# Finish phase: FFN tail moved one tile later, with the work of all five queues reordered

A Trainium2 kernel in raw Bass, reviewed for correctness before it was run.

## The reference

~~~python
import numpy as np
import jax
import jax.numpy as jnp
def _softmax(x, axis=-1):
    return jax.nn.softmax(x, axis=axis)
def _gelu(x):
    return jax.nn.gelu(x, approximate=True)
def _silu(x):
    return jax.nn.silu(x)
def _sigmoid(x):
    return jax.nn.sigmoid(x)
def _layernorm(x, axis=-1, eps=1e-05):
    m = jnp.mean(x, axis=axis, keepdims=True)
    v = jnp.var(x, axis=axis, keepdims=True)
    return (x - m) / jnp.sqrt(v + eps)
def _scatter_add(tgt, idx, src, axis=0):
    return tgt.at[idx].add(src)
def _segment_sum(src, seg, n):
    return jax.ops.segment_sum(src, seg, n)
kernel_name = 'mk_sandwich_d1_jaxref_r2_2c6d74'
def setup_inputs(seed: int=0):
    np.random.seed(seed)
    _w = jnp.asarray
    def _L0_attn_setup():
        import jax, jax.numpy as jnp
        import numpy as np
        NUM_HEADS = 16
        key = jax.random.key(seed)
        ks = jax.random.split(key, 9)
        B, S, D = (2, 1024, 1024)
        scale = 1.0 / np.sqrt(D).astype(np.float32)
        x = jax.random.normal(ks[0], (B, S, D), jnp.float32)
        wq = jax.random.normal(ks[1], (D, D), jnp.float32) * scale
        wk = jax.random.normal(ks[2], (D, D), jnp.float32) * scale
        wv = jax.random.normal(ks[3], (D, D), jnp.float32) * scale
        wo = jax.random.normal(ks[4], (D, D), jnp.float32) * scale
        bq = jax.random.normal(ks[5], (D,), jnp.float32) * 0.02
        bk = jax.random.normal(ks[6], (D,), jnp.float32) * 0.02
        bv = jax.random.normal(ks[7], (D,), jnp.float32) * 0.02
        bo = jax.random.normal(ks[8], (D,), jnp.float32) * 0.02
        return {'x': x, 'wq': wq, 'bq': bq, 'wk': wk, 'bk': bk, 'wv': wv, 'bv': bv, 'wo': wo, 'bo': bo}
    _L0_attn_in = _L0_attn_setup()
    def _L0_ffn_setup():
        import jax, jax.numpy as jnp
        import numpy as np
        B, T, D = (4, 512, 1024)
        N, S, H = (8, 8, 8)
        ETA = 1.0
        key = jax.random.key(seed)
        ks = jax.random.split(key, 9)
        return {'x': jax.random.normal(ks[0], (B, T, D), jnp.float32), 'select_weight': jax.random.normal(ks[1], (N, D, S), jnp.float32) / D, 'select_mean_diff': jax.random.normal(ks[2], (N, D), jnp.float32) / D, 'imp_center': jax.random.normal(ks[3], (N,), jnp.float32), 'imp_slope': jax.random.normal(ks[4], (N,), jnp.float32) * 5.0, 'lora_update': jax.random.normal(ks[5], (N, D, H), jnp.float32) * 0.02, 'lora_degen': jax.random.normal(ks[6], (N, D, H), jnp.float32) * 0.02, 'bias_w': jax.random.normal(ks[7], (N, D), jnp.float32) * 0.02, 'debias_w': jax.random.normal(ks[8], (N, D), jnp.float32) * 0.02}
    _L0_ffn_in = _L0_ffn_setup()
    _d = {'L0_attn_x': _L0_attn_in['x'], 'L0_attn_wq': _L0_attn_in['wq'], 'L0_attn_bq': _L0_attn_in['bq'], 'L0_attn_wk': _L0_attn_in['wk'], 'L0_attn_bk': _L0_attn_in['bk'], 'L0_attn_wv': _L0_attn_in['wv'], 'L0_attn_bv': _L0_attn_in['bv'], 'L0_attn_wo': _L0_attn_in['wo'], 'L0_attn_bo': _L0_attn_in['bo'], 'L0_ffn_select_weight': _L0_ffn_in['select_weight'], 'L0_ffn_select_mean_diff': _L0_ffn_in['select_mean_diff'], 'L0_ffn_imp_center': _L0_ffn_in['imp_center'], 'L0_ffn_imp_slope': _L0_ffn_in['imp_slope'], 'L0_ffn_lora_update': _L0_ffn_in['lora_update'], 'L0_ffn_lora_degen': _L0_ffn_in['lora_degen'], 'L0_ffn_bias_w': _L0_ffn_in['bias_w'], 'L0_ffn_debias_w': _L0_ffn_in['debias_w']}
    _x0 = _d['L0_attn_x']
    _d['L0_attn_x'] = jax.random.normal(jax.random.fold_in(jax.random.key(seed), 1), (2, 2048, 1024), dtype=_x0.dtype)
    del _x0
    return _d
def reference(L0_attn_x, L0_attn_wq, L0_attn_bq, L0_attn_wk, L0_attn_bk, L0_attn_wv, L0_attn_bv, L0_attn_wo, L0_attn_bo, L0_ffn_select_weight, L0_ffn_select_mean_diff, L0_ffn_imp_center, L0_ffn_imp_slope, L0_ffn_lora_update, L0_ffn_lora_degen, L0_ffn_bias_w, L0_ffn_debias_w):
    def _L0_attn_ref(x, wq, bq, wk, bk, wv, bv, wo, bo):
        import jax, jax.numpy as jnp
        import numpy as np
        NUM_HEADS = 16
        B, S, D = x.shape
        H = NUM_HEADS
        hd = D // H
        inv_sqrt_hd = jnp.float32(1.0 / np.sqrt(hd))
        q = (x @ wq.T + bq).reshape(B, S, H, hd)
        k = (x @ wk.T + bk).reshape(B, S, H, hd)
        v = (x @ wv.T + bv).reshape(B, S, H, hd)
        scores = jnp.einsum('bqhd,bkhd->bhqk', q, k) * inv_sqrt_hd
        causal = jnp.triu(jnp.ones((S, S), dtype=bool), k=1)
        scores = jnp.where(causal[None, None, :, :], -jnp.inf, scores)
        probs = jax.nn.softmax(scores, axis=-1)
        attn = jnp.einsum('bhqk,bkhd->bqhd', probs, v).reshape(B, S, D)
        return attn @ wo.T + bo
    def _L0_ffn_ref(x, select_weight, select_mean_diff, imp_center, imp_slope, lora_update, lora_degen, bias_w, debias_w):
        import jax, jax.numpy as jnp
        import numpy as np
        B, T, D = (4, 512, 1024)
        N, S, H = (8, 8, 8)
        ETA = 1.0
        x_diff = x[:, None, :, :] - select_mean_diff[None, :, None, :]
        x_diff = x_diff / jnp.linalg.norm(x_diff, axis=3, keepdims=True)
        cont = jnp.einsum('nds,bntd->bnts', select_weight, x_diff) ** 2
        score = cont.sum(axis=-1)
        gate = jax.nn.sigmoid(imp_slope[None, :, None] * (score - imp_center[None, :, None]))
        sel_scale = gate.max(axis=1)[..., None]
        sel_idx = gate.argmax(axis=1)
        debias = jnp.take(debias_w, sel_idx, axis=0)
        bias = jnp.take(bias_w, sel_idx, axis=0)
        upd = jnp.take(lora_update, sel_idx, axis=0)
        dgn = jnp.take(lora_degen, sel_idx, axis=0)
        x_debias = x - debias
        mod_x = jnp.einsum('btdh,btd->bth', upd, x_debias)
        degen_up = jnp.einsum('btdh,bth->btd', dgn, mod_x)
        mod_x_bias = ETA * (bias + degen_up)
        return (1.0 - sel_scale) * x + sel_scale * mod_x_bias
    x = L0_attn_x
    x = x + _layernorm(_L0_attn_ref(_layernorm(x, axis=-1), L0_attn_wq, L0_attn_bq, L0_attn_wk, L0_attn_bk, L0_attn_wv, L0_attn_bv, L0_attn_wo, L0_attn_bo), axis=-1)
    x = x + _layernorm(_L0_ffn_ref(_layernorm(x, axis=-1), L0_ffn_select_weight, L0_ffn_select_mean_diff, L0_ffn_imp_center, L0_ffn_imp_slope, L0_ffn_lora_update, L0_ffn_lora_degen, L0_ffn_bias_w, L0_ffn_debias_w), axis=-1)
    return x
_drawn_inputs = setup_inputs
def setup_inputs(seed=0):
    import zlib
    import numpy as np
    out = dict(_drawn_inputs(seed))
    spreads = {}
    factors = {'L0_attn_bq': 4.513, 'L0_attn_bk': 8.0, 'L0_ffn_debias_w': 5.239}
    for name, (base, spread) in spreads.items():
        noise = np.random.default_rng([zlib.crc32(name.encode()), seed]).standard_normal(out[name].shape)
        drawn = base * np.exp(spread * noise) if base else spread * noise
        out[name] = jnp.asarray(drawn.astype(out[name].dtype))
    for name, factor in factors.items():
        out[name] = (out[name] * factor).astype(out[name].dtype)
    return out
~~~

## The kernel before

This version passed the check below.

Parts that the change does not touch are left out, as marked.

~~~python
import math
from contextlib import ExitStack
import concourse.bass as bass
from concourse import mybir
ALU = mybir.AluOpType
ACT = mybir.ActivationFunctionType
F32 = mybir.dt.float32
F16 = mybir.dt.float16
BF16 = mybir.dt.bfloat16
AX_X = mybir.AxisListType.X
P = 128
B, S, D, H = 2, 2048, 1024, 16
HD = D // H
BH = B * H
KT = D // P
EPS = 1e-5
QT = S // P
N_EXP, N_SEL, N_LOW = 8, 8, 8
FF = N_EXP * N_SEL + N_EXP * N_LOW + N_EXP
LOWS = N_EXP * N_LOW
BIAS_HI, BIAS_LO = LOWS, LOWS + 32
X_SCALE, W_SCALE, QKV_SCALE, P_SCALE = 2.0 ** 4, 2.0 ** 8, 2.0 ** 3, 2.0 ** 8
LOG_P_SCALE = math.log(P_SCALE)
PROJ_UNSCALE = QKV_SCALE / (X_SCALE * W_SCALE)
SOFTMAX_SCALE = HD ** -0.5 / QKV_SCALE ** 2
OUT_UNSCALE = 1.0 / (QKV_SCALE * W_SCALE)
FFN_SCALE = 2.0 ** 12
DOTS_UNSCALE = 1.0 / (X_SCALE * FFN_SCALE)
PAIRS = BH // 2
HALF_PAIRS = PAIRS // B
HEADS = (slice(0, HD), slice(HD, P))
W_COLS = KT * P + P
CHUNK = 8
STEPS = []
# ... lines 35 to 37 left out
NSTEP = len(STEPS)
PER_ROUND = 3
N_ROUND = NSTEP // PER_ROUND
NTASK = 2 * NSTEP
LAG = 3
S_RING, P_RING, HL_RING, PT_RING = 3, 3, 6, 4
N_UNIT = 12
UNITS = {"start": [(m, c) for c in range(4) for m in "kqv"],
# ... lines 46 to 51 left out
KIND = {PAIRS - 1: "last", HALF_PAIRS - 2: "pre", HALF_PAIRS - 1: "turn"}
order_of = lambda p: UNITS["start" if p == 0 else KIND.get(p - 1, "mid")]
WHICH = {"q": 0, "k": 1, "v": 2}
ATOMS = {"q": KT, "k": KT, "v": 4 * KT}
STEPS_PER_UNIT = NSTEP // N_UNIT
last_step = lambda kind, m: STEPS_PER_UNIT * (1 + max(u for u, (n, c) in enumerate(UNITS[kind]) if n == m)) - 1
SPLITS = {kind: {1: "q", last_step(kind, "k") + 1: "k", last_step(kind, "v") + 1: "v"} for kind in ("mid", "pre", "turn")}
SPLITS["last"] = {}
LN_TILES = S // P
NORM_STEPS = [{3 * p + i: 5 + 7 * i for i in range(3)} for p in range(5)] + [{15: 5}] + [{}] * (PAIRS - 6)
TURN_CHUNKS = [0, 1, 3, 2]
TURN_TILES = [4 * c + i for c in TURN_CHUNKS for i in range(4)]
TURN_STEPS = {"pre": {8 + 2 * i: i for i in range(8)}, "turn": {2 * i: 8 + i for i in range(8)}}
START_AT = [4 * (u // 3) + 6 + u % 3 for u in range(N_UNIT)]
FIRST_LATE = min(u for u in range(N_UNIT) if START_AT[u] >= LN_TILES)
def units_ending(kind, i):
    return [i // STEPS_PER_UNIT] if UNITS[kind] and i >= 0 and i % STEPS_PER_UNIT == STEPS_PER_UNIT - 1 else []
def attend_phase(nc, x, w_pairs, unit_in, mask_in, xn_scratch, o_scratch, arena, fin):
    with ExitStack() as ctx:
        sb = lambda name, shape, dt: ctx.enter_context(nc.sbuf_tensor(name, shape, dt))
        psum = lambda name: ctx.enter_context(nc.psum_tensor(name, [P, 512], F32))
        sem = lambda name: ctx.enter_context(nc.semaphore(name))
# ... lines 74 to 104 left out
        s_ps = [ctx.enter_context(nc.psum_tensor(f"s_ps{i}", [P, CHUNK * P], F32)) for i in range(S_RING)]
# ... lines 106 to 278 left out
        def _(pe):
# ... lines 280 to 302 left out
            def times_v(p, i, h):
# ... lines 304 to 319 left out
                mm.then_inc(pv_done, 1)
            def project(p, u, a0, a1):
                m, c = order_of(p)[u]
                bank = bank_of(p, u)
# ... lines 324 to 348 left out
            def body(p, kind):
                for i in range(NSTEP):
# ... lines 351 to 353 left out
                    if UNITS[kind]:
                        u, part = i // STEPS_PER_UNIT, i % STEPS_PER_UNIT
                        atoms = ATOMS[UNITS[kind][u][0]] // STEPS_PER_UNIT
                        project(p + 1, u, part * atoms, (part + 1) * atoms)
                    for h in range(2):
                        times_v(p, i, h)
            pe.wait_ge(consts_loaded, 48)
            for u in range(N_UNIT):
                project(0, u, 0, ATOMS[order_of(0)[u][0]])
            pe.wait_ge(set_done, 2)
            pe.wait_ge(full_done, N_UNIT)
# ... lines 365 to 723 left out
def finish_inputs(nc, ctx, x, o_scratch, wo, b_o, ident_in, ffn_in, ffn_probe, ffn_mix, own_in, rank_in, center, slope):
    arena = ctx.enter_context(nc.sbuf_tensor("arena", [P, 2 * KT * S], F16))
# ... lines 726 to 734 left out
    fin = dict(
        arena=arena,
        ident=ctx.enter_context(nc.sbuf_tensor("ident_bc", [P, P], F32)),
# ... lines 738 to 767 left out
def finish_phase(nc, fin, out):
    with ExitStack() as ctx:
        sb = lambda name, shape, dt: ctx.enter_context(nc.sbuf_tensor(name, shape, dt))
        psum = lambda name, shape: ctx.enter_context(nc.psum_tensor(name, shape, F32))
        sem = lambda name: ctx.enter_context(nc.semaphore(name))
        ring = lambda n, name, shape, dt: [sb(f"{name}{i}", shape, dt) for i in range(n)]
        NT = B * QT
        HALF = 512
        halves = [slice(0, HALF), slice(HALF, D)]
        SEL, LOW, DIF = slice(0, 64), slice(64, 128), slice(128, 136)
        DIST_SCALE = X_SCALE ** 2 / D
        OT, XIN, X1, X2, SC = 3, 3, 5, 4, 4
        ident, w_hi, w_lo, bo_row = fin["ident"], fin["w_hi"], fin["w_lo"], fin["bo_row"]
        ffn_w, probe, own, rank = fin["ffn_w"], fin["probe"], fin["own"], fin["rank"]
        center_row, slope_row = fin["center_row"], fin["slope_row"]
        ones = sb("ones", [2 * N_EXP, P], F32)
        own_dots = sb("own_dots", [2 * N_EXP, FF], F32)
        offsets = sb("offsets", [P, FF], F32)
        minus_half = sb("minus_half_c", [P, 1], F32)
        ot = ring(OT, "ot", [P, 2 * KT, P], F16)
        x_in = ring(XIN, "x_in_c", [P, D], F32)
        attn = ring(2, "attn", [P, D], F32)
        x1 = ring(X1, "x1_", [P, D], F32)
        x2 = ring(X2, "x2_", [P, D], F32)
        x2_hl = ring(2, "x2_hl", [P, 2 * D], F16)
        x2t = ring(2, "x2t", [P, 2 * KT, P], F16)
        square = sb("square", [P, D], F32)
        mixed = ring(2, "mixed", [P, D], F32)
        y = ring(2, "y", [P, D], F32)
        result = ring(2, "result", [P, D], F32)
        stats = sb("stats_c", [P, 2, 6], F32)
        attn_sum, attn_var, attn_rstd = (ring(SC, n, [P, 1], F32) for n in ("attn_sum", "attn_var", "attn_rstd"))
        moments = ring(SC, "moments_c", [P, 2], F32)
        x1_var, neg_mean, x1_rstd, shift, part2, norm2 = (
            ring(SC, n, [P, 1], F32) for n in ("x1_var", "neg_mean", "x1_rstd", "shift", "part2", "norm2"))
        y_sum, y_var, y_rstd = (ring(SC, n, [P, 1], F32) for n in ("y_sum", "y_var", "y_rstd"))
        dots = sb("dots", [P, 2 * 64], F32)
        dots2 = sb("dots2", [P, 64], F32)
        select = sb("select", [P, 10, N_EXP], F32)
        sel_scale = ring(2, "sel_scale", [P, 1], F32)
        sel_out = ring(2, "sel_out", [P, 1], F32)
        sel_rest = ring(2, "sel_rest", [P, 1], F32)
        top_rank = sb("top_rank", [P, 1], F32)
        ident16 = sb("ident16_c", [P, P], F16)
        low_rank = sb("low_rank", [P, LOWS], F32)
        mix = sb("mix", [P, 2 * P], F16)
        mix_t = sb("mix_t", [P, 2 * P], F16)
        proj_ps = [[psum(f"proj_ps{i}{h}", [P, HALF]) for h in range(2)] for i in range(2)]
        ffn_ps = [psum(f"ffn_ps{i}", [P, HALF]) for i in range(2)]
        dots_ps = psum("dots_ps", [P, FF])
        mix_ps = psum("mix_ps", [P, 2 * P])
        set_done = sem("set_done_c")
        fill_done = sem("fill_done")
        own_ps_done = sem("own_ps_done")
        own_done = sem("own_done")
        offsets_ps_done = sem("offsets_ps_done")
        offsets_done = sem("offsets_done")
        x_loaded = [sem(f"x_loaded_c{i}") for i in range(XIN)]
        ot_loaded = [sem(f"ot_loaded{i}") for i in range(OT)]
        proj_done = sem("proj_done")
        attn_done = sem("attn_done")
        attn_sum_done = sem("attn_sum_done")
        attn_var_done = sem("attn_var_done")
        attn_rstd_done = sem("attn_rstd_done")
        x1_done = sem("x1_done")
        stats_done = sem("stats_done_c")
        moments_done = sem("moments_done_c")
        x1_var_done = sem("x1_var_done")
        x1_rstd_done = sem("x1_rstd_done")
        shift_done = sem("shift_done")
        part2_done = sem("part2_done")
        norm2_done = sem("norm2_done")
        x2_done = sem("x2_done")
        x2_hi_done = sem("x2_hi_done")
        x2_lo_done = sem("x2_lo_done")
        x2t_loaded = [sem(f"x2t_loaded{i}") for i in range(2)]
        dots_ps_done = sem("dots_ps_done")
        dots_read = sem("dots_read")
        gate_step = sem("gate_step")
        logit_done = sem("logit_done")
        gate_exp_done = sem("gate_exp_done")
        mix_done = sem("mix_done")
        mix_ps_done = sem("mix_ps_done")
        mix_t_done = sem("mix_t_done")
        ffn_done = sem("ffn_done")
        mixed_done = sem("mixed_done")
        y_done = sem("y_done")
        y_sum_done = sem("y_sum_done")
        y_var_done = sem("y_var_done")
        y_rstd_done = sem("y_rstd_done")
        result_done = sem("result_done")
        stored = [sem(f"stored{i}") for i in range(2)]
        x_view, o_view = fin["x_view"], fin["o_view"]
        out_view = out.rearrange("(b t p) d -> b t p d", b=B, t=QT)
        def steps(step):
            for m in range(NT + 4):
                step(m, lambda d: 0 <= m + d < NT)
        block = ctx.enter_context(nc.Block())
        @block.sync
        def _(sp):
            def load_x(m):
                if m >= XIN:
                    sp.wait_ge(x1_done, m - XIN + 1)
                sp.dma_start(x_in[m % XIN][:], x_view[m // QT, m % QT]).then_inc(x_loaded[m % XIN], 16)
            def load_o(m):
                if m >= OT:
                    sp.wait_ge(proj_done, 2 * (m - OT) + 2)
                sp.dma_start_transpose(ot[m % OT][:], o_view[m // QT, m % QT]).then_inc(ot_loaded[m % OT], 16)
            def transpose_x2(m):
                sp.wait_ge(x2_lo_done, m + 1)
                if m >= 2:
                    sp.wait_ge(dots_ps_done, m - 1)
                sp.dma_start_transpose(x2t[m % 2][:], x2_hl[m % 2][:]).then_inc(x2t_loaded[m % 2], 16)
            def store(m):
                sp.wait_ge(result_done, m + 1)
                sp.dma_start(out_view[m // QT, m % QT], result[m % 2][:]).then_inc(stored[m % 2], 16)
            def step(m, has):
                if has(1):
                    load_x(m + 1)
                if has(2):
                    load_o(m + 2)
                if has(-1):
                    transpose_x2(m - 1)
                if has(-3):
                    store(m - 3)
            load_o(0)
            load_x(0)
            load_o(1)
            steps(step)
            for i in range(2):
                sp.wait_ge(stored[i], 16 * (NT // 2))
        @block.tensor
        def _(pe):
            def project(m, h):
                if h == 0:
                    pe.wait_ge(ot_loaded[m % OT], 16 * (m // OT + 1))
                if m >= 2:
                    pe.wait_ge(attn_done, 2 * (m - 2) + 1 + h)
                for k in range(KT):
                    hi, lo = ot[m % OT][:, k, :], ot[m % OT][:, KT + k, :]
                    ps = proj_ps[m % 2][h]
                    nc.tensor.matmul(ps[:], lo, w_hi[:, k, halves[h]], start=(k == 0), stop=False)
                    nc.tensor.matmul(ps[:], hi, w_lo[:, k, halves[h]], start=False, stop=False)
                    mm = nc.tensor.matmul(ps[:], hi, w_hi[:, k, halves[h]], start=False, stop=(k == KT - 1))
                mm.then_inc(proj_done, 1)
            def ffn_dots(m):
                pe.wait_ge(x2t_loaded[m % 2], 16 * (m // 2 + 1))
                if m == 0:
                    pe.wait_ge(offsets_done, 2)
                else:
                    pe.wait_ge(dots_read, m)
                for k in range(KT):
                    hi, lo = x2t[m % 2][:, k, :], x2t[m % 2][:, KT + k, :]
                    nc.tensor.matmul(dots_ps[:], lo, fin["ffn_hi"][:, k, :], start=(k == 0), stop=False)
                    nc.tensor.matmul(dots_ps[:], hi, fin["ffn_lo"][:, k, :], start=False, stop=False)
                    mm = nc.tensor.matmul(dots_ps[:], hi, fin["ffn_hi"][:, k, :], start=False, stop=(k == KT - 1))
                mm.then_inc(dots_ps_done, 1)
            def mix_transpose(m):
                pe.wait_ge(mix_done, m + 1)
                if m >= 1:
                    pe.wait_ge(mix_t_done, m)
                for i in range(2):
                    block = slice(i * P, (i + 1) * P)
                    mm = nc.tensor.matmul(mix_ps[:, block], mix[:, block], ident16[:], start=True, stop=True)
                mm.then_inc(mix_ps_done, 1)
            def ffn_mix_out(m):
                pe.wait_ge(mix_t_done, m + 1)
                for h in range(2):
                    if m >= 1:
                        pe.wait_ge(mixed_done, 2 * (m - 1) + 1 + h)
                    nc.tensor.matmul(ffn_ps[h][:], mix_t[:, 0:P], fin["mix_w1"][:, halves[h]], start=True, stop=False)
                    nc.tensor.matmul(ffn_ps[h][:], mix_t[:, P:2 * P], fin["mix_w2"][:, halves[h]], start=False,
                                     stop=True).then_inc(ffn_done, 1)
            def step(m, has):
                if has(-3):
                    mix_transpose(m - 3)
                if has(0):
                    project(m, 0)
                if m == 0:
                    for k in range(KT):
                        mm = nc.tensor.matmul(dots_ps[0:2 * N_EXP, :], probe[:, k, :], ffn_w[:, k, :], start=(k == 0),
                                              stop=(k == KT - 1))
                    mm.then_inc(own_ps_done, 1)
                if m == 1:
                    pe.wait_ge(own_done, 1)
                    nc.tensor.matmul(dots_ps[:], ones[:], own_dots[:], start=True, stop=True).then_inc(offsets_ps_done, 1)
                if has(-3):
                    ffn_mix_out(m - 3)
                if has(-2):
                    ffn_dots(m - 2)
                if has(0):
                    project(m, 1)
            pe.wait_ge(fill_done, 3)
            steps(step)
        @block.vector
        def _(dve):
            nc.vector.memset(ones[:], 1.0).then_inc(fill_done, 1)
            nc.vector.memset(mix[:], 0.0).then_inc(fill_done, 1)
            nc.vector.tensor_copy(ident16[:], ident[:]).then_inc(fill_done, 1)
            dve.wait_ge(fill_done, 3)
            def attention_out(m, h):
                dve.wait_ge(proj_done, 2 * m + 1 + h)
                if h == 0 and m >= 2:
                    dve.wait_ge(attn_sum_done, m - 1)
                    dve.wait_ge(x1_done, m - 1)
                nc.vector.scalar_tensor_tensor(attn[m % 2][:, halves[h]], proj_ps[m % 2][h][:], OUT_UNSCALE,
                                               bo_row[:, halves[h]], ALU.mult, ALU.add).then_inc(attn_done, 1)
            def residual(m):
                dve.wait_ge(attn_rstd_done, m + 1)
                dve.wait_ge(x_loaded[m % XIN], 16 * (m // XIN + 1))
                if m >= X1:
                    dve.wait_ge(result_done, m - X1 + 1)
                    dve.wait_ge(x2_done, m - X1 + 1)
                nc.vector.scalar_tensor_tensor(x1[m % X1][:], attn[m % 2][:], attn_rstd[m % SC][:], x_in[m % XIN][:],
                                               ALU.mult, ALU.add).then_inc(x1_done, 1)
            def x1_stats(m):
                dve.wait_ge(x1_done, m + 1)
                for h in range(2):
                    bn = nc.vector.bn_stats(stats[:, h, :], x1[m % X1][:, halves[h]])
                bn.then_inc(stats_done, 1)
                dve.wait_ge(stats_done, m + 1)
                if m >= SC:
                    dve.wait_ge(norm2_done, m - SC + 1)
                    dve.wait_ge(shift_done, m - SC + 1)
                nc.vector.bn_aggr(moments[m % SC][:], stats[:].rearrange("p h e -> p (h e)")).then_inc(moments_done, 1)
            GATE_STEPS = 18
            num, dist, inv, score, off, logit, gate1, gate, first, chosen = (select[:, i, :] for i in range(10))
            count = [0]
            def counted(op):
                count[0] += 1
                op.then_inc(gate_step, 1)
            def settled():
                dve.wait_ge(gate_step, count[0])
            def gate_logits(m):
                dve.wait_ge(dots_ps_done, m + 1)
                dve.wait_ge(norm2_done, m + 1)
                counted(nc.vector.scalar_tensor_tensor(dots[:], dots_ps[:, 0:128], DOTS_UNSCALE, offsets[:, 0:128],
                                                       ALU.mult, ALU.subtract))
                nc.vector.scalar_tensor_tensor(dist, dots_ps[:, DIF], -2.0 * DOTS_UNSCALE * DIST_SCALE, offsets[:, DIF],
                                               ALU.mult, ALU.add).then_inc(dots_read, 1)
                settled()
                dve.wait_ge(dots_read, m + 1)
                counted(nc.vector.scalar_tensor_tensor(dots2[:], dots[:, SEL], DIST_SCALE, dots[:, SEL], ALU.mult, ALU.mult))
                counted(nc.vector.tensor_scalar(dist, dist, norm2[m % SC][:], None, ALU.add))
                settled()
                counted(nc.vector.tensor_reduce(num, dots2[:].rearrange("p (n s) -> p n s", n=N_EXP), AX_X, ALU.add))
                counted(nc.vector.reciprocal(inv, dist))
                settled()
                counted(nc.vector.tensor_tensor(score, num, inv, ALU.mult))
                settled()
                counted(nc.vector.tensor_tensor(off, score, center_row[:], ALU.subtract))
                settled()
                nc.vector.tensor_tensor(logit, off, slope_row[:], ALU.mult).then_inc(logit_done, 1)
            def gates(m):
                dve.wait_ge(gate_exp_done, m + 1)
                counted(nc.vector.tensor_scalar(gate1, gate1, 1.0, None, ALU.add))
                settled()
                counted(nc.vector.reciprocal(gate, gate1))
                settled()
                if m >= 2:
                    dve.wait_ge(y_done, m - 1)
                    dve.wait_ge(mixed_done, 2 * m - 2)
                counted(nc.vector.tensor_reduce(sel_scale[m % 2][:], gate, AX_X, ALU.max))
                settled()
                counted(nc.vector.tensor_scalar(sel_out[m % 2][:], sel_scale[m % 2][:], 1.0 / W_SCALE, None, ALU.mult))
                counted(nc.vector.tensor_scalar(sel_rest[m % 2][:], sel_scale[m % 2][:], -1.0 / X_SCALE, 1.0 / X_SCALE,
                                                ALU.mult, ALU.add))
                counted(nc.vector.scalar_tensor_tensor(first, gate, sel_scale[m % 2][:], rank[:], ALU.is_equal, ALU.mult))
                settled()
                counted(nc.vector.tensor_reduce(top_rank[:], first, AX_X, ALU.max))
                settled()
                if m >= 1:
                    dve.wait_ge(mix_ps_done, m)
                bias_ones = mix[:, P + BIAS_HI:2 * P].rearrange("p (a n) -> p a n", a=2)[:, :, 0:N_EXP]
                counted(nc.vector.tensor_scalar(bias_ones, rank[:].unsqueeze(1).broadcast_to([P, 2, N_EXP]), top_rank[:],
                                                None, ALU.is_equal))
                counted(nc.vector.tensor_scalar(chosen, rank[:], top_rank[:], None, ALU.is_equal))
                settled()
                counted(nc.vector.tensor_tensor(low_rank[:].rearrange("p (n h) -> p n h", n=N_EXP),
                                                dots[:, LOW].rearrange("p (n h) -> p n h", n=N_EXP),
                                                chosen.unsqueeze(2).broadcast_to([P, N_EXP, N_LOW]), ALU.mult))
                settled()
                low_hi = mix[:].rearrange("p (a n) -> p a n", a=2)[:, :, 0:LOWS]
                counted(nc.vector.tensor_copy(low_hi, low_rank[:].unsqueeze(1).broadcast_to([P, 2, LOWS])))
                settled()
                assert count[0] == GATE_STEPS * (m + 1), count
                nc.vector.tensor_tensor(mix[:, LOWS:P], low_rank[:], mix[:, 0:LOWS], ALU.subtract).then_inc(mix_done, 1)
            def ffn_out(m):
                dve.wait_ge(mixed_done, 2 * m + 2)
                if m >= 2:
                    dve.wait_ge(y_sum_done, m - 1)
                    dve.wait_ge(result_done, m - 1)
                nc.vector.scalar_tensor_tensor(y[m % 2][:], x2[m % X2][:], sel_rest[m % 2][:], mixed[m % 2][:], ALU.mult,
                                               ALU.add).then_inc(y_done, 1)
            def last_residual(m):
                dve.wait_ge(y_rstd_done, m + 1)
                if m >= 2:
                    dve.wait_ge(stored[m % 2], 16 * (m // 2))
                nc.vector.scalar_tensor_tensor(result[m % 2][:], y[m % 2][:], y_rstd[m % SC][:], x1[m % X1][:], ALU.mult,
                                               ALU.add).then_inc(result_done, 1)
            def step(m, has):
                if has(-1):
                    attention_out(m - 1, 1)
                    residual(m - 1)
                    x1_stats(m - 1)
                if has(0):
                    attention_out(m, 0)
                if m == 0:
                    dve.wait_ge(own_ps_done, 1)
                    nc.vector.tensor_tensor(own_dots[:], dots_ps[0:2 * N_EXP, :], own[:], ALU.mult).then_inc(own_done, 1)
                if m == 1:
                    dve.wait_ge(offsets_ps_done, 1)
                    nc.vector.tensor_copy(offsets[:, 0:128], dots_ps[:, 0:128]).then_inc(offsets_done, 1)
                    nc.vector.tensor_scalar(offsets[:, DIF], dots_ps[:, DIF], DIST_SCALE, None, ALU.mult).then_inc(
                        offsets_done, 1)
                    dve.wait_ge(offsets_done, 2)
                if has(-2):
                    gate_logits(m - 2)
                if has(-3):
                    ffn_out(m - 3)
                if has(-2):
                    gates(m - 2)
                if has(-3):
                    last_residual(m - 3)
            steps(step)
        @block.scalar
        def _(act):
            def sum_squares(tile, to, done):
                nc.scalar.activation(square[:], tile, ACT.Square, accum_out=to).then_inc(done, 1)
            def attention_squares(m):
                act.wait_ge(attn_done, 2 * m + 2)
                if m >= SC:
                    act.wait_ge(attn_var_done, m - SC + 1)
                sum_squares(attn[m % 2][:], attn_sum[m % SC][:], attn_sum_done)
            def x2_norm(m):
                act.wait_ge(shift_done, m + 1)
                if m >= X2:
                    act.wait_ge(y_done, m - X2 + 1)
                    act.wait_ge(x2_lo_done, m - X2 + 1)
                nc.scalar.activation(x2[m % X2][:], x1[m % X1][:], ACT.Identity, bias=shift[m % SC][:],
                                     scale=x1_rstd[m % SC][:]).then_inc(x2_done, 1)
            def x2_high(m):
                act.wait_ge(x2_done, m + 1)
                if m >= 2:
                    act.wait_ge(x2t_loaded[m % 2], 16 * (m // 2))
                nc.scalar.activation(x2_hl[m % 2][:, 0:D], x2[m % X2][:], ACT.Copy).then_inc(x2_hi_done, 1)
            def gate_exp(m):
                act.wait_ge(logit_done, m + 1)
                nc.scalar.activation(select[:, 6, :], select[:, 5, :], ACT.Exp, scale=-1.0).then_inc(gate_exp_done, 1)
            def mix_transposed(m):
                act.wait_ge(mix_ps_done, m + 1)
                if m >= 1:
                    act.wait_ge(ffn_done, 2 * m)
                nc.scalar.activation(mix_t[:], mix_ps[:], ACT.Copy).then_inc(mix_t_done, 1)
            def ffn_gated(m):
                for h in range(2):
                    act.wait_ge(ffn_done, 2 * m + 1 + h)
                    if h == 0 and m >= 2:
                        act.wait_ge(y_done, m - 1)
                    nc.scalar.activation(mixed[m % 2][:, halves[h]], ffn_ps[h][:], ACT.Copy,
                                         scale=sel_out[m % 2][:]).then_inc(mixed_done, 1)
            def y_squares(m):
                act.wait_ge(y_done, m + 1)
                if m >= SC:
                    act.wait_ge(y_var_done, m - SC + 1)
                sum_squares(y[m % 2][:], y_sum[m % SC][:], y_sum_done)
            def step(m, has):
                if has(-3):
                    mix_transposed(m - 3)
                if has(-1):
                    attention_squares(m - 1)
                if has(-3):
                    ffn_gated(m - 3)
                if has(-1):
                    x2_norm(m - 1)
                if has(-2):
                    gate_exp(m - 2)
                if has(-1):
                    x2_high(m - 1)
                if has(-3):
                    y_squares(m - 3)
            steps(step)
        @block.gpsimd
        def _(pool):
            nc.gpsimd.memset(minus_half[:], -0.5).then_inc(set_done, 1)
            pool.wait_ge(set_done, 1)
            def zero_mean_rstd(m, total, var, rstd, total_done, var_done, rstd_done, read):
                pool.wait_ge(total_done, m + 1)
                if m >= SC:
                    pool.wait_ge(read, m - SC + 1)
                nc.gpsimd.tensor_scalar(var[m % SC][:], total[m % SC][:], 1.0 / D, EPS, ALU.mult, ALU.add).then_inc(
                    var_done, 1)
                pool.wait_ge(var_done, m + 1)
                nc.gpsimd.tensor_tensor(rstd[m % SC][:], var[m % SC][:], minus_half[:], ALU.pow).then_inc(rstd_done, 1)
            def x2_scale(m):
                at = m % SC
                pool.wait_ge(moments_done, m + 1)
                if m >= SC:
                    pool.wait_ge(x2_done, m - SC + 1)
                    pool.wait_ge(dots_read, m - SC + 1)
                nc.gpsimd.tensor_scalar(neg_mean[at][:], moments[at][:, 0:1], -1.0, None, ALU.mult)
                nc.gpsimd.tensor_scalar(x1_var[at][:], moments[at][:, 1:2], EPS, X_SCALE ** -2, ALU.add, ALU.mult).then_inc(
                    x1_var_done, 1)
                pool.wait_ge(x1_var_done, m + 1)
                nc.gpsimd.tensor_tensor(x1_rstd[at][:], x1_var[at][:], minus_half[:], ALU.pow).then_inc(x1_rstd_done, 1)
                pool.wait_ge(x1_rstd_done, m + 1)
                nc.gpsimd.tensor_tensor(shift[at][:], neg_mean[at][:], x1_rstd[at][:], ALU.mult).then_inc(shift_done, 1)
                nc.gpsimd.tensor_tensor(part2[at][:], moments[at][:, 1:2], x1_rstd[at][:], ALU.mult).then_inc(part2_done, 1)
                pool.wait_ge(part2_done, m + 1)
                nc.gpsimd.tensor_tensor(norm2[at][:], part2[at][:], x1_rstd[at][:], ALU.mult).then_inc(norm2_done, 1)
            def x2_low(m):
                pool.wait_ge(x2_hi_done, m + 1)
                if m >= 2:
                    pool.wait_ge(x2t_loaded[m % 2], 16 * (m // 2))
                nc.gpsimd.tensor_tensor(x2_hl[m % 2][:, D:2 * D], x2[m % X2][:], x2_hl[m % 2][:, 0:D],
                                        ALU.subtract).then_inc(x2_lo_done, 1)
            def step(m, has):
                if has(-1):
                    zero_mean_rstd(m - 1, attn_sum, attn_var, attn_rstd, attn_sum_done, attn_var_done, attn_rstd_done,
                                   x1_done)
                    x2_scale(m - 1)
                    x2_low(m - 1)
                if has(-3):
                    zero_mean_rstd(m - 3, y_sum, y_var, y_rstd, y_sum_done, y_var_done, y_rstd_done, result_done)
            steps(step)
def attention_ffn(nc, x, w_pairs, w_o, b_o, ffn_in, ffn_probe, ffn_mix, center, slope, ident, unit_rows, mask, own,
                  rank, out):
    xn_scratch = nc.dram_tensor("xn_scratch", (S // P, P, 2 * D), F16, kind="Internal").ap()
    o_scratch = nc.dram_tensor("o_scratch", (B, QT, P, 2, D), F16, kind="Internal").ap()
    with ExitStack() as ctx:
        fin = finish_inputs(nc, ctx, x, o_scratch, w_o, b_o, ident, ffn_in, ffn_probe, ffn_mix, own, rank, center, slope)
        attend_phase(nc, x, w_pairs, unit_rows, mask, xn_scratch, o_scratch, fin["arena"], fin)
        finish_phase(nc, fin, out)
def kernel(L0_attn_x, L0_attn_wq, L0_attn_bq, L0_attn_wk, L0_attn_bk, L0_attn_wv, L0_attn_bv, L0_attn_wo, L0_attn_bo,
           L0_ffn_select_weight, L0_ffn_select_mean_diff, L0_ffn_imp_center, L0_ffn_imp_slope, L0_ffn_lora_update,
           L0_ffn_lora_degen, L0_ffn_bias_w, L0_ffn_debias_w):
    import ml_dtypes
    import numpy as np
    import concourse.bacc as bacc
    from concourse.bass_utils import run_bass_kernel_spmd
    a = np.asarray
    by_column = lambda w: a(w).transpose(1, 0, 2).reshape(D, -1)
    hp = HALF_PAIRS
    w_in = np.stack([a(w).T.reshape(KT, P, hp, P).transpose(2, 1, 0, 3).reshape(hp, P, KT * P)
                     for w in (L0_attn_wq, L0_attn_wk, L0_attn_wv)], axis=1)
    bias = np.zeros((hp, 3, P, P), np.float32)
    bias[:, 0, :, 0], bias[:, 1, :, 0] = a(L0_attn_bq).reshape(hp, P), a(L0_attn_bk).reshape(hp, P)
    bias[:, 2] = np.broadcast_to(a(L0_attn_bv).reshape(hp, 1, P), (hp, P, P))
    w_pairs = np.concatenate([w_in, bias], axis=3)
    expert = np.concatenate([np.repeat(np.arange(N_EXP), N_SEL), N_EXP + np.repeat(np.arange(N_EXP), N_LOW),
                             np.arange(N_EXP)])
    by_half = lambda m: np.tile(m.reshape(2, HD, P).transpose(1, 0, 2), (2, 1, 1)).astype(ml_dtypes.bfloat16)
    arrays = {
        "x": a(L0_attn_x).reshape(B * S, D),
        "w_pairs": w_pairs,
        "w_o": a(L0_attn_wo).T,
        "b_o": a(L0_attn_bo),
        "ffn_in": np.concatenate([by_column(L0_ffn_select_weight), by_column(L0_ffn_lora_update),
                                  a(L0_ffn_select_mean_diff).T], axis=1),
        "ffn_probe": np.concatenate([a(L0_ffn_select_mean_diff).T, a(L0_ffn_debias_w).T], axis=1),
        "ffn_mix": np.concatenate([a(L0_ffn_lora_degen).transpose(0, 2, 1).reshape(-1, D), a(L0_ffn_bias_w)]),
        "center": a(L0_ffn_imp_center),
        "slope": a(L0_ffn_imp_slope),
        "ident": np.eye(P, dtype=np.float32),
        "unit_rows": by_half(np.eye(P)),
        "mask": by_half(np.where(np.arange(P)[None, :] > np.arange(P)[:, None], -1e30, 0.0)),
        "own": (np.arange(2 * N_EXP)[:, None] == expert[None, :]).astype(np.float32),
        "rank": np.broadcast_to(np.arange(N_EXP, 0, -1, dtype=np.float32), (P, N_EXP)),
    }
    nc = bacc.Bacc("TRN2", target_bir_lowering=False, num_devices=1)
    given, aps = {}, []
    for name, array in arrays.items():
        array = np.ascontiguousarray(array)
        given[f"in_{name}"] = array
        aps.append(nc.dram_tensor(f"in_{name}", array.shape, mybir.dt.from_np(array.dtype), kind="ExternalInput").ap())
    aps.append(nc.dram_tensor("out", (B * S, D), F32, kind="ExternalOutput").ap())
    attention_ffn(nc, *aps)
    result = run_bass_kernel_spmd(nc, [given], core_ids=[0])
    return result.results[0]["out"].reshape(B, S, D)
~~~

## The change

The finish phase is software-pipelined over 32 row tiles. The change runs the FFN tail (gated scaling, blend, square sum, last residual, store) four steps behind the projection instead of three. The PE queue now puts the next projection and the FFN dots ahead of the mix output. The DVE, ACT and Pool queues take the older tile's tail early in a step, so that each engine finds its inputs ready and waits less on the gate chain.

~~~diff
--- before.py
+++ after.py
@@ -887,10 +887,10 @@
                 if has(2):
                     load_o(m + 2)
                 if has(-1):
                     transpose_x2(m - 1)
-                if has(-3):
-                    store(m - 3)
+                if has(-4):
+                    store(m - 4)
             load_o(0)
             load_x(0)
             load_o(1)
             steps(step)
@@ -938,26 +938,26 @@
                     nc.tensor.matmul(ffn_ps[h][:], mix_t[:, 0:P], fin["mix_w1"][:, halves[h]], start=True, stop=False)
                     nc.tensor.matmul(ffn_ps[h][:], mix_t[:, P:2 * P], fin["mix_w2"][:, halves[h]], start=False,
                                      stop=True).then_inc(ffn_done, 1)
             def step(m, has):
+                if has(0):
+                    project(m, 0)
                 if has(-3):
                     mix_transpose(m - 3)
-                if has(0):
-                    project(m, 0)
                 if m == 0:
                     for k in range(KT):
                         mm = nc.tensor.matmul(dots_ps[0:2 * N_EXP, :], probe[:, k, :], ffn_w[:, k, :], start=(k == 0),
                                               stop=(k == KT - 1))
                     mm.then_inc(own_ps_done, 1)
                 if m == 1:
                     pe.wait_ge(own_done, 1)
                     nc.tensor.matmul(dots_ps[:], ones[:], own_dots[:], start=True, stop=True).then_inc(offsets_ps_done, 1)
-                if has(-3):
-                    ffn_mix_out(m - 3)
                 if has(-2):
                     ffn_dots(m - 2)
                 if has(0):
                     project(m, 1)
+                if has(-3):
+                    ffn_mix_out(m - 3)
             pe.wait_ge(fill_done, 3)
             steps(step)
         @block.vector
         def _(dve):
@@ -1067,12 +1067,17 @@
                                                ALU.add).then_inc(result_done, 1)
             def step(m, has):
                 if has(-1):
                     attention_out(m - 1, 1)
+                if has(-4):
+                    ffn_out(m - 4)
+                if has(-1):
                     residual(m - 1)
                     x1_stats(m - 1)
                 if has(0):
                     attention_out(m, 0)
+                if has(-4):
+                    last_residual(m - 4)
                 if m == 0:
                     dve.wait_ge(own_ps_done, 1)
                     nc.vector.tensor_tensor(own_dots[:], dots_ps[0:2 * N_EXP, :], own[:], ALU.mult).then_inc(own_done, 1)
                 if m == 1:
@@ -1082,14 +1087,9 @@
                         offsets_done, 1)
                     dve.wait_ge(offsets_done, 2)
                 if has(-2):
                     gate_logits(m - 2)
-                if has(-3):
-                    ffn_out(m - 3)
-                if has(-2):
                     gates(m - 2)
-                if has(-3):
-                    last_residual(m - 3)
             steps(step)
         @block.scalar
         def _(act):
             def sum_squares(tile, to, done):
@@ -1131,22 +1131,22 @@
                 if m >= SC:
                     act.wait_ge(y_var_done, m - SC + 1)
                 sum_squares(y[m % 2][:], y_sum[m % SC][:], y_sum_done)
             def step(m, has):
+                if has(-4):
+                    ffn_gated(m - 4)
+                if has(-1):
+                    attention_squares(m - 1)
+                if has(-4):
+                    y_squares(m - 4)
                 if has(-3):
                     mix_transposed(m - 3)
-                if has(-1):
-                    attention_squares(m - 1)
-                if has(-3):
-                    ffn_gated(m - 3)
                 if has(-1):
                     x2_norm(m - 1)
                 if has(-2):
                     gate_exp(m - 2)
                 if has(-1):
                     x2_high(m - 1)
-                if has(-3):
-                    y_squares(m - 3)
             steps(step)
         @block.gpsimd
         def _(pool):
             nc.gpsimd.memset(minus_half[:], -0.5).then_inc(set_done, 1)
@@ -1184,12 +1184,13 @@
             def step(m, has):
                 if has(-1):
                     zero_mean_rstd(m - 1, attn_sum, attn_var, attn_rstd, attn_sum_done, attn_var_done, attn_rstd_done,
                                    x1_done)
+                if has(-4):
+                    zero_mean_rstd(m - 4, y_sum, y_var, y_rstd, y_sum_done, y_var_done, y_rstd_done, result_done)
+                if has(-1):
                     x2_scale(m - 1)
                     x2_low(m - 1)
-                if has(-3):
-                    zero_mean_rstd(m - 3, y_sum, y_var, y_rstd, y_sum_done, y_var_done, y_rstd_done, result_done)
             steps(step)
 def attention_ffn(nc, x, w_pairs, w_o, b_o, ffn_in, ffn_probe, ffn_mix, center, slope, ident, unit_rows, mask, own,
                   rank, out):
     xn_scratch = nc.dram_tensor("xn_scratch", (S // P, P, 2 * D), F16, kind="Internal").ap()
~~~

## The check

The check is the build for the chip, then a run in the instruction-level simulator with its race detector on. The run must end, and the outputs must be finite and agree with the reference within bounds. The ways it can end:

A. it passes
B. a data race: two accesses to the same memory (SBUF, PSUM or DRAM) that nothing orders, a PSUM bank conflict among them
C. a semaphore race: a wait that different increments can meet, or an increment or clear that is not ordered with a wait and can change what the wait sees
D. deadlock or hang: instructions wait on each other for ever, whether the build finds the cycle, the simulator stops, or the run times out
E. NaN or inf turns up in an output or on the way
F. wrong values: finite, but they differ from the reference by more than the check allows
G. a read of memory that was never written or still holds another tile's data, or an access out of bounds
H. the build refuses the kernel: no space, an operand or instruction that the hardware rules do not allow, or a check of the builder such as low-precision accumulation
I. the chip stops the program with an error

## The review, before the run

Notation: at step m the tail now handles tile m-4. `steps` runs m = 0..35, so tile 31 reaches `store(m - 4)` at m = 35. The final waits of 16·16 on each `stored[i]` are met.

**Deadlock, traced for step m**
- ACT opens with `ffn_gated(m-4)`. It needs `ffn_mix_out(m-4)`, the end of PE step m-1, which needs `mix_transposed(m-4)` from ACT step m-1. That in turn needs `mix_transpose(m-4)`, early in PE step m-1.
- DVE `ffn_out(m-4)` needs that `ffn_gated`. `residual(m-1)` needs `attention_squares(m-1)` and Pool's first call.
- `last_residual(m-4)` needs `y_squares(m-4)`, which comes before every ACT wait on this step's gates.
- SP `store(m-4)` needs DVE step m. `transpose_x2(m-1)` ahead of it needs `gate_exp(m-2)`, whose `ffn_dots(m-2)` uses the transpose issued at SP step m-1.
- No cycle appears. The drain steps 32..35 also close.

**Rings**
- `x1` (5): written at step t+1, last read at t+4, rewritten at t+6 behind `result_done` and `x2_done`. Safe.
- `x2` (4): `ffn_out(t)` at step t+4, rewritten at t+5 behind `y_done >= m-3` and `x2_lo_done`. Safe.
- `sel_out`/`sel_rest` (2): `gates(t+2)` shares step t+4 with their last readers. It waits for `y_done` t+1 and `mixed_done` 2t+2, both produced earlier in the trace. Safe.
- `mixed`, `y`, `result` (2): guarded by `y_done`, by `y_sum_done` with `result_done`, and by `stored`. The counts match.
- `norm2` is read after `dots_read` fires. `moments_done` of the later tile still follows that read in DVE order. Safe.
- DMA semaphores are per slot, and each slot's previous transfer is waited for before the next. Increment counts are unchanged, and `GATE_STEPS` still totals 18.

**PSUM**
- `proj_ps`, `ffn_ps`, `dots_ps` and `mix_ps` are each ordered by their own semaphores.
- One side protection is gone. Formerly `ffn_mix_out(m-3)`, with its wait on `mix_t_done`, preceded `ffn_dots(m-2)`. Now PE can write `dots_ps` while ACT reads `mix_ps`.
- That is harmless in separate banks. The two tensors take 544 and 1024 bytes, so an allocator that packs them would put both in one bank. The Trainium skill's PSUM page counts any two engines on one bank and quadrant as a collision. The code shown does not settle the placement.

**Least trusted: the single `square` buffer on ACT**
- Both `attention_squares` and `y_squares` write all of it through `nc.scalar.activation(square[:], tile, ACT.Square, accum_out=to)`. Nothing guards it explicitly.
- Before, `x2_norm(m-1)` stood between them. Its `shift_done` wait follows `attn_sum_done` through Pool and DVE, so the first write was known to be complete.
- Now step m has `attention_squares(m-1)` directly followed by `y_squares(m-4)`. The second waits for `y_done` m-3, raised by `ffn_out(m-4)`, which DVE runs before `residual(m-1)`. It also waits for an old `y_var_done`. Neither depends on `attn_sum_done` m.
- The first instance is m = 4: `attention_squares(3)`, then `y_squares(0)` waiting only for `y_done >= 1`. Only queue order separates two writes of 128×1024 fp32.
- The reverse pair stays ordered: `attention_out(m-1, 1)` follows `last_residual(m-5)`, which needed `y_rstd_done`.
- The kernel puts semaphores on same-engine hazards elsewhere, even pure reuse: DVE waits on its own `x1_done`, `y_done` and `result_done`. In the old order every such pair outside PE was ordered, so that pass does not show that the detector excuses a same-engine double write.

The values should be unaffected, because `square` is never read. Numerics, shapes and initialisation are unchanged. The open question is whether the detector accepts queue order alone for a write after a write.

Chances: A 0.38, B 0.52, C 0.02, D 0.04, E 0.005, F 0.02, G 0.01, H 0.005, I 0.00.

Forecast: B.

## The result

The version failed with a data race.

~~~text
RaceCondition: Single-core race (core 0)
WRITE(square) without proper synchronization with prior op WRITE(square) which is Activation instruction #2119, but this WRITE is only synchronized with Activation instructions through #2118.
Prior Instruction I-52860 : ACT Activation wait:S[attn_done]>=8 out=[dt.float32@square_set:[[1024, 128], [1, 1024]], dt.float32@attn_sum3_set:[[1, 128], [1, 1]]] in=[dt.float32@attn1_set:[[1024, 128], [1, 1024]], 0, 1, 0] func=ActivationFunctionType.Square  update:S[attn_sum_done]++1
Current Instruction I-52862 : ACT Activation wait:S[y_done]>=1 out=[dt.float32@square_set:[[1024, 128], [1, 1024]], dt.float32@y_sum0_set:[[1, 128], [1, 1]]] in=[dt.float32@y0_set:[[1024, 128], [1, 1024]], 0, 1, 0] func=ActivationFunctionType.Square  update:S[y_sum_done]++1
~~~

## The repair

A later version passed the same check. Against the failing version:

~~~diff
--- before.py
+++ after.py
@@ -785,19 +785,19 @@
         offsets = sb("offsets", [P, FF], F32)
         minus_half = sb("minus_half_c", [P, 1], F32)
         ot = ring(OT, "ot", [P, 2 * KT, P], F16)
         x_in = ring(XIN, "x_in_c", [P, D], F32)
         attn = ring(2, "attn", [P, D], F32)
         x1 = ring(X1, "x1_", [P, D], F32)
         x2 = ring(X2, "x2_", [P, D], F32)
         x2_hl = ring(2, "x2_hl", [P, 2 * D], F16)
         x2t = ring(2, "x2t", [P, 2 * KT, P], F16)
-        square = sb("square", [P, D], F32)
+        square = ring(2, "square", [P, D], F32)
         mixed = ring(2, "mixed", [P, D], F32)
         y = ring(2, "y", [P, D], F32)
         result = ring(2, "result", [P, D], F32)
         stats = sb("stats_c", [P, 2, 6], F32)
         attn_sum, attn_var, attn_rstd = (ring(SC, n, [P, 1], F32) for n in ("attn_sum", "attn_var", "attn_rstd"))
         moments = ring(SC, "moments_c", [P, 2], F32)
         x1_var, neg_mean, x1_rstd, shift, part2, norm2 = (
             ring(SC, n, [P, 1], F32) for n in ("x1_var", "neg_mean", "x1_rstd", "shift", "part2", "norm2"))
         y_sum, y_var, y_rstd = (ring(SC, n, [P, 1], F32) for n in ("y_sum", "y_var", "y_rstd"))
@@ -1086,25 +1086,25 @@
                     nc.vector.tensor_scalar(offsets[:, DIF], dots_ps[:, DIF], DIST_SCALE, None, ALU.mult).then_inc(
                         offsets_done, 1)
                     dve.wait_ge(offsets_done, 2)
                 if has(-2):
                     gate_logits(m - 2)
                     gates(m - 2)
             steps(step)
         @block.scalar
         def _(act):
-            def sum_squares(tile, to, done):
-                nc.scalar.activation(square[:], tile, ACT.Square, accum_out=to).then_inc(done, 1)
+            def sum_squares(n, tile, to, done):
+                nc.scalar.activation(square[n][:], tile, ACT.Square, accum_out=to).then_inc(done, 1)
             def attention_squares(m):
                 act.wait_ge(attn_done, 2 * m + 2)
                 if m >= SC:
                     act.wait_ge(attn_var_done, m - SC + 1)
-                sum_squares(attn[m % 2][:], attn_sum[m % SC][:], attn_sum_done)
+                sum_squares(0, attn[m % 2][:], attn_sum[m % SC][:], attn_sum_done)
             def x2_norm(m):
                 act.wait_ge(shift_done, m + 1)
                 if m >= X2:
                     act.wait_ge(y_done, m - X2 + 1)
                     act.wait_ge(x2_lo_done, m - X2 + 1)
                 nc.scalar.activation(x2[m % X2][:], x1[m % X1][:], ACT.Identity, bias=shift[m % SC][:],
                                      scale=x1_rstd[m % SC][:]).then_inc(x2_done, 1)
             def x2_high(m):
                 act.wait_ge(x2_done, m + 1)
@@ -1124,19 +1124,19 @@
                     act.wait_ge(ffn_done, 2 * m + 1 + h)
                     if h == 0 and m >= 2:
                         act.wait_ge(y_done, m - 1)
                     nc.scalar.activation(mixed[m % 2][:, halves[h]], ffn_ps[h][:], ACT.Copy,
                                          scale=sel_out[m % 2][:]).then_inc(mixed_done, 1)
             def y_squares(m):
                 act.wait_ge(y_done, m + 1)
                 if m >= SC:
                     act.wait_ge(y_var_done, m - SC + 1)
-                sum_squares(y[m % 2][:], y_sum[m % SC][:], y_sum_done)
+                sum_squares(1, y[m % 2][:], y_sum[m % SC][:], y_sum_done)
             def step(m, has):
                 if has(-4):
                     ffn_gated(m - 4)
                 if has(-1):
                     attention_squares(m - 1)
                 if has(-4):
                     y_squares(m - 4)
                 if has(-3):
                     mix_transposed(m - 3)
~~~

## Which parts matter

Each of these was run through the same check:

- the repair without its part at lines 794 to 794 (from `square = sb("square", [P, D], F32)`) of the failing version: was refused by the build ("AssertionError: activation partition size mismatch: AP[0] has 1024 partitions, AP[1] has 128 partitions /   line 864, in steps: step(m, lambda d: 0 <= m + d < NT) /   line 1138, in step: attention_squares(m - 1)")

## Why

**The fault.** `square` is one buffer, `square = sb("square", [P, D], F32)`. Both square-sum routines on the ACT queue write all of it through `nc.scalar.activation(square[:], tile, ACT.Square, accum_out=to)`. No wait names the buffer; earlier waits ordered its writes indirectly.

**How the message arises.** The prior instruction waits for `attn_done` 8 and writes `attn_sum3`. Since `attention_squares(m)` waits for `2 * m + 2`, it is `attention_squares(3)`. The current one waits for `y_done` 1 and writes `y_sum0`, so it is `y_squares(0)`. The new ACT `step` runs both at step 4, the first step where `has(-1)` and `has(-4)` both hold.

ACT's order there is the two activations of `ffn_gated(0)`, then `attention_squares(3)`, then `y_squares(0)`. `y_done` 1 is raised by `ffn_out(0)`, which waits for `mixed_done` 2, the second `ffn_gated(0)` activation. The wait therefore proves ACT's work complete only up to the activation just before `attention_squares(3)`. That fits "only synchronized with Activation instructions through #2118" when the prior write is #2119. `attn_sum_done` 4 is not in that chain: DVE runs `ffn_out(0)` before `residual(3)`, whose `attn_rstd_done` wait would have brought it in. The `y_var_done` wait does not apply at tile 0. By the code, the same pair recurs at steps 4 to 32.

**Why the old order passed.** `x2_norm(m - 1)` stood between the two writes. Its `shift_done` wait goes back through `moments_done`, `x1_done`, `attn_rstd_done` and `attn_var_done` to `attn_sum_done` of the same tile. The change moved `y_squares` ahead of that wait.

**The repair.** `square` becomes a ring of two. The `n` argument sends attention squares to `square[0]` and y squares to `square[1]`, so the two writes no longer overlap. This removes the overlap and adds no ordering. Each buffer's successive writes are still ordered:

- For `square[0]`, `x2_norm` of one step precedes the next step's `attention_squares`.
- For `square[1]`, the `y_done` that the next `y_squares` waits for comes from an `ffn_out` placed on DVE after the previous `last_residual`, which waited for `y_rstd_done` and so for `y_sum_done`.

**Which lines count.** All the repair's lines form one edit. Leaving out the allocation line was refused by the build, because `square[n][:]` then indexes inside the single tensor. That run shows only that the allocation and the indexing belong together; it is not a separate test of the race. No repair line touches the new step order, so that order passes once the buffer is split.

**Not settled.** A wait for `attn_sum_done` in front of `y_squares` should also satisfy the detector, at the cost of a stall; not run.

## On a chip

Probably only the checker objects. The Trainium skill's PSUM page calls ScalarE's queue strict FIFO, nothing in the finish phase reads `square`, and the two sums go to separate tiles, `attn_sum` and `y_sum`. This rests on that page and the code; no chip run is shown.

## The review in hindsight

The review was right, and it named the exact pair before the run: "The first instance is m = 4: `attention_squares(3)`, then `y_squares(0)` waiting only for `y_done >= 1`." The deciding step was to ask what used to order the two writes of `square`, to find it in the `shift_done` wait of `x2_norm`, and to see that the new order put `y_squares` ahead of it. It also cleared the reverse pair by a correct chain through `y_rstd_done`.

The hedge of 0.38 on a pass came from not knowing whether the detector accepts queue order for two writes by one engine. The message settles that it did not here. The supporting sentence "In the old order every such pair outside PE was ordered" covers more pairs than the review writes out, and this run does not test it.

The other doubt, `dots_ps` written while ACT reads `mix_ps`, did not come true in this check: the repaired version keeps that order and passes.

## What to carry to other kernels

When a queue's work is reordered, list the scratch buffers that several instructions of that engine write, including outputs nobody reads, and ask which wait used to prove the earlier write complete. A wait that happened to stand between two writers is lost when one of them moves ahead of it. In the run above, program order on one engine did not satisfy the race detector for a write after a write. Here, giving each stream its own dump buffer cleared the race; with such a split, check also what orders each stream's own successive writes.
